# A change to a kernel

A Trainium2 kernel in raw Bass. Each change is traced through the code before it is run; then its result is given, and at the end why.

## The inputs

From the reference program:

~~~python
kernel_name = 'mk_dlrm_tower_d1_rec_r8_86a3d9'
~~~

The reference program's inputs, by name, type and shape:

~~~text
dense_ctx: float32 [2048, 16]
ids: int32 [2048, 27]
tbl_0: float32 [1000, 128]
tbl_1: float32 [125000, 128]
tbl_2: float32 [1000, 128]
tbl_3: float32 [1250, 128]
tbl_4: float32 [12500, 128]
tbl_5: float32 [1250, 128]
tbl_6: float32 [12500, 128]
tbl_7: float32 [1250, 128]
tbl_8: float32 [1250, 128]
tbl_9: float32 [1250, 128]
tbl_10: float32 [12500, 128]
tbl_11: float32 [1000, 128]
tbl_12: float32 [1000, 128]
tbl_13: float32 [1000, 128]
tbl_14: float32 [1250, 128]
tbl_15: float32 [12500, 128]
tbl_16: float32 [1250, 128]
tbl_17: float32 [1000, 128]
tbl_18: float32 [12500, 128]
tbl_19: float32 [1000, 128]
tbl_20: float32 [1000, 128]
tbl_21: float32 [12500, 128]
tbl_22: float32 [1250, 128]
tbl_23: float32 [1250, 128]
tbl_24: float32 [1000, 128]
tbl_25: float32 [1000, 128]
tbl_26: float32 [1000, 128]
W_top1: float32 [3823, 512]
b_top1: float32 [512]
W_top2: float32 [512, 256]
b_top2: float32 [256]
W_top3: float32 [256, 1]
~~~

## The kernel

This version passes the check below.

~~~python
from contextlib import ExitStack
import numpy as np
import concourse.bass as bass
from concourse import mybir
F32 = mybir.dt.float32
F32R = mybir.dt.float32r
ALU = mybir.AluOpType
ACT = mybir.ActivationFunctionType
P = 128
NF = 27
BATCH, DENSE, H1, H2 = 2048, 16, 512, 256
NC = BATCH // P
NPAIR = NF * (NF - 1) // 2
SHIFTS = NPAIR // NF
TAIL = NPAIR + DENSE + 1
KT = -(-TAIL // P)
KLAST = TAIL - (KT - 1) * P
NK = NF + KT
NT = NK + H2 * (H1 // P) // H1
GROUP = 4
NG = -(-NF // GROUP)
FP = 32
Q = P // FP
QUADS = P // (Q * Q)
SLOTS = 18
AHEAD = 6
LAST_GROUPS = {1: 1, 3: 2, 6: 3}
STAGE = 4
def features(g):
    return range(g * GROUP, min((g + 1) * GROUP, NF))
def mlp_tower(nc, t, out):
    ids = t["ids"].rearrange("(c p) f -> c p f", p=P)
    dense = t["dense_ctx"].rearrange("(c t j) d -> c j t d", t=FP, j=Q)
    with ExitStack() as ctx:
        def sb(name, shape, dt=F32):
            return ctx.enter_context(nc.sbuf_tensor(name, shape, dt))
        def psum(name, shape):
            return ctx.enter_context(nc.psum_tensor(name, shape, F32))
        def sem(name):
            return ctx.enter_context(nc.semaphore(name))
        w1h = sb("w1_high", [P, NK, H1], F32R)
        w1l = sb("w1_low", [P, NK, H1], F32R)
        xs = [sb(f"x_split{i}", [P, 2, P, FP], F32R) for i in range(2)]
        rows = sb("rows", [P, SLOTS, P])
        AW = (NF + SHIFTS) * NF
        arena = sb("arena", [P, max(AW + NF * FP, STAGE * H1)])
        w_stage = arena[:, 0:STAGE * H1].rearrange("p (s n) -> p s n", s=STAGE)
        d_feat = arena[:, 0:NF * FP].rearrange("p (g t) -> p g t", t=FP)
        full = arena[:, 0:AW].rearrange("p (g f) -> p g f", f=NF)
        d_samp = arena[:, AW:AW + NF * FP].rearrange("p (g f) -> p g f", f=FP)
        h1 = arena[:, AW:AW + H1]
        h2 = arena[:, AW:AW + H2]
        packed = sb("packed", [P, KT * P])
        th = sb("turned_high", [P, H1 // P, P], F32R)
        tl = sb("turned_low", [P, H1 // P, P], F32R)
        w2h = sb("w2_high", [P, H1 // P, H2], F32R)
        w2l = sb("w2_low", [P, H1 // P, H2], F32R)
        b2 = sb("b2", [P, H2])
        w3 = sb("w3", [P, H2])
        ident = sb("ident", [P, P])
        idx = [sb(f"idx{i}", [P, NF], t["ids"].dtype) for i in range(2)]
        y = sb("y", [P, NC])
        yt = arena[0:NC, AW:AW + P]
        acc = [psum(f"acc{i}", [P, H1]) for i in range(2)]
        xt = psum("x_turned_bank", [P, GROUP, P])
        gram = [psum(f"gram{i}", [P, Q, 2, P]) for i in range(2)]
        w_whole = [gram[s // 2][:, s % 2 * (Q // 2):(s % 2 + 1) * (Q // 2), :, :].rearrange("p i h b -> p (i h b)")
                   for s in range(STAGE)]
        misc = psum("misc", [P, H1])
        misc_turn = misc[:, :].rearrange("p (k b) -> p k b", b=P)
        gathered = [sem(f"gathered{s}") for s in range(SLOTS)]
        idx_in = [sem(f"idx_in{i}") for i in range(2)]
        w_in = [sem(f"w_in{s}") for s in range(STAGE)]
        w_high, w_low = sem("w_high"), sem("w_low")
        whole_act, whole_dve = sem("whole_act"), sem("whole_dve")
        ident_in, consts_in, cleared = sem("ident_in"), sem("consts_in"), sem("cleared")
        dense_in, slots_freed = sem("dense_in"), sem("slots_freed")
        x_turned, x_high, x_low = sem("x_turned"), sem("x_high"), sem("x_low")
        gram_done, gram_read = sem("gram_done"), sem("gram_read")
        gram_half = sem("gram_half")
        d_turned, full_done, pack_done = sem("d_turned"), sem("full_done"), sem("pack_done")
        pair_turned, pair_high, pair_low = sem("pair_turned"), sem("pair_high"), sem("pair_low")
        acc_done, h1_done = sem("acc_done"), sem("h1_done")
        h1_turned, h1t_high, h1t_low = sem("h1_turned"), sem("h1t_high"), sem("h1t_low")
        fc2_done, h2_done, y_done = sem("fc2_done"), sem("h2_done"), sem("y_done")
        y_turned, y_copied, stored = sem("y_turned"), sem("y_copied"), sem("stored")
        CONSTS = 2 * 16
        def tile_rows(k):
            return KLAST if k == NK - 1 else P
        def weights_before(g):
            return range((g - 1) * GROUP + AHEAD if g else 0, min(g * GROUP + AHEAD, NT))
        def whole_by_dve(k):
            return k % STAGE == STAGE - 1
        def wait_whole(engine, k):
            if whole_by_dve(k):
                engine.wait_ge(whole_dve, k // STAGE + 1)
            else:
                engine.wait_ge(whole_act, k - k // STAGE + 1)
        def split_tile(k):
            n = tile_rows(k)
            if k < NK:
                return w1h[0:n, k, :], w1l[0:n, k, :]
            ks = slice((k - NK) * (H1 // H2), (k - NK + 1) * (H1 // H2))
            return [w[:, ks, :].rearrange("p k n -> p (k n)") for w in (w2h, w2l)]
        def slot_of(par, f):
            n = par * NF + f
            return n % SLOTS, n // SLOTS
        USES = 2 * NF // SLOTS
        block = ctx.enter_context(nc.Block())
        @block.sync
        def _(sp):
            def load_ids(m, par, c):
                sp.dma_start(idx[par][:, :], ids[c]).then_inc(idx_in[par], 16)
            def load_dense(c):
                for j in range(Q):
                    sp.dma_start(packed[FP * j:FP * j + FP, NPAIR:NPAIR + DENSE],
                                 dense[c, j]).then_inc(dense_in, 16)
            load_ids(0, 0, 0)
            sp.dma_start(ident[:, :], t["ident"]).then_inc(ident_in, 16)
            load_ids(0, 1, 1)
            w2_tiles = t["W_top2"].rearrange("(t k p) n -> t p k n", p=P, k=H1 // H2)
            for k in range(NT):
                n, stage, a = tile_rows(k), w_stage[:, k % STAGE], (k - NF) * P
                if k >= STAGE:
                    sp.wait_ge(w_high, k - STAGE + 1)
                    wait_whole(sp, k - STAGE)
                if k < NF:
                    sp.dma_start(stage, t["w1"][k * P:(k + 1) * P]).then_inc(w_in[k % STAGE], 16)
                elif k < NK:
                    sp.dma_start(stage[0:n], t["w1_tail"][a:a + n]).then_inc(w_in[k % STAGE], 16)
                else:
                    sp.dma_start(stage.rearrange("p (k n) -> p k n", n=H2), w2_tiles[k - NK]).then_inc(w_in[k % STAGE], 16)
            sp.dma_start(b2[:, :], t["b_top2"].to_broadcast([P, H2])).then_inc(consts_in, 16)
            sp.dma_start(w3[:, :], t["W_top3"].to_broadcast([P, H2])).then_inc(consts_in, 16)
            sp.wait_ge(cleared, 1)
            load_dense(0)
            def chunk(m, par, last=False):
                c = 2 * m + par
                if not last:
                    sp.wait_ge(x_turned, (c + 1) * NF)
                    load_ids(m, par, c + 2)
                if not (last and par == 1):
                    sp.wait_ge(pair_turned, c + 1)
                    load_dense(c + 1)
            with sp.Fori(0, NC // 2 - 1) as m:
                for par in range(2):
                    chunk(m, par)
            for par in range(2):
                chunk(NC // 2 - 1, par, last=True)
            sp.wait_ge(y_copied, 1)
            sp.dma_start(out.rearrange("(c p) o -> c (p o)", p=P), yt).then_inc(stored, 16)
            sp.wait_ge(stored, 16)
        @block.gpsimd
        def _(pool):
            def gathers(m, par, first=False):
                pool.wait_ge(idx_in[par], 16 * (m + 1))
                for f in range(NF):
                    slot, _ = slot_of(par, f)
                    n = par * NF + f - SLOTS
                    if n >= 0 or not first:
                        pool.wait_ge(x_turned, m * (2 * NF) + n + 1)
                    if not first:
                        pool.sem_inc(slots_freed, 1)
                    nc.gpsimd.indirect_dma_start(
                        rows[:, slot, :], None, t[f"tbl_{f}"],
                        bass.IndirectOffsetOnAxis(ap=idx[par][:, f:f + 1], axis=0),
                    ).then_inc(gathered[slot], 16)
            for par in range(2):
                gathers(0, par, first=True)
            with pool.Fori(1, NC // 2) as m:
                for par in range(2):
                    gathers(m, par)
        @block.tensor
        def _(pe):
            def turn(m, par, f):
                slot, use = slot_of(par, f)
                pe.wait_ge(gathered[slot], (m * USES + use + 1) * 16)
                if f % GROUP == 0 and not (isinstance(m, int) and m == 0 and par == 0 and f == 0):
                    pe.wait_ge(x_low, (m * 2 + par) * NG + f // GROUP)
                nc.tensor.transpose(xt[:, f % GROUP, :], rows[:, slot, :], ident[:, :]).then_inc(x_turned, 1)
            def turn_group(m, par, g):
                for f in features(g):
                    turn(m, par, f)
            def fc1(m, par, fs, first=False):
                for f in fs:
                    if f == 0 and not first:
                        pe.wait_ge(h1_done, m * 2 + par - 1)
                    if f % GROUP == 0:
                        pe.wait_ge(x_low, (m * 2 + par) * NG + f // GROUP + 1)
                    if first and par == 0:
                        pe.wait_ge(w_low, f + 1)
                    xh, xl = xs[par][:, 0, :, f], xs[par][:, 1, :, f]
                    nc.tensor.matmul(acc[par][:, :], xh, w1h[:, f, :], start=f == 0, stop=False)
                    nc.tensor.matmul(acc[par][:, :], xh, w1l[:, f, :], start=False, stop=False)
                    nc.tensor.matmul(acc[par][:, :], xl, w1h[:, f, :], start=False, stop=False)
            def grams(m, par, q):
                if isinstance(m, int) and m == 0 and par == 0 and q < 2:
                    pe.wait_ge(cleared, 1)
                    pe.wait_ge(w_low, NT)
                else:
                    pe.wait_ge(gram_read, (m * 2 + par) * QUADS + q - 1)
                for i in range(Q):
                    s = (q * Q + i) * Q
                    mm = nc.tensor.matmul(gram[q % 2][:, i, :, :], xs[par][:, 0, s:s + Q, :],
                                          xs[par][:, :, s:s + Q, :], start=True, stop=True)
                mm.then_inc(gram_done, 1)
            def turn_pairs(m, par, c):
                pe.wait_ge(pack_done, c + 1)
                pe.wait_ge(dense_in, (c + 1) * (Q * 16))
                if not (isinstance(c, int) and c == 0):
                    pe.wait_ge(h2_done, c)
                for k in range(KT):
                    tr = nc.tensor.transpose(misc_turn[:, k, :], packed[:, k * P:(k + 1) * P], ident[:, :])
                tr.then_inc(pair_turned, 1)
            def fc1_pairs(m, par, c):
                pe.wait_ge(pair_high, c + 1)
                if isinstance(c, int) and c == 0:
                    pe.wait_ge(w_low, NK)
                size = [P] * (KT - 1) + [KLAST]
                for k, n in enumerate(size):
                    nc.tensor.matmul(acc[par][:, :], th[0:n, k, :], w1h[0:n, NF + k, :], start=False, stop=False)
                    nc.tensor.matmul(acc[par][:, :], th[0:n, k, :], w1l[0:n, NF + k, :], start=False, stop=False)
                pe.wait_ge(pair_low, c + 1)
                for k, n in enumerate(size):
                    mm = nc.tensor.matmul(acc[par][:, :], tl[0:n, k, :], w1h[0:n, NF + k, :],
                                          start=False, stop=k == KT - 1)
                mm.then_inc(acc_done, 1)
            def turn_h1(c):
                pe.wait_ge(h1_done, c + 1)
                for k in range(H1 // P):
                    tr = nc.tensor.transpose(misc_turn[:, k, :], h1[:, k * P:(k + 1) * P], ident[:, :])
                tr.then_inc(h1_turned, 1)
            def fc2(c, bank=misc):
                pe.wait_ge(h1t_high, c + 1)
                if bank is misc:
                    pe.wait_ge(h1t_low, c + 1)
                if isinstance(c, int) and c == 0:
                    pe.wait_ge(w_low, NT)
                for k in range(H1 // P):
                    nc.tensor.matmul(bank[:, 0:H2], th[:, k, :], w2h[:, k, :], start=k == 0, stop=False)
                    nc.tensor.matmul(bank[:, 0:H2], th[:, k, :], w2l[:, k, :], start=False, stop=False)
                if bank is not misc:
                    pe.wait_ge(h1t_low, c + 1)
                for k in range(H1 // P):
                    mm = nc.tensor.matmul(bank[:, 0:H2], tl[:, k, :], w2h[:, k, :], start=False, stop=k == H1 // P - 1)
                mm.then_inc(fc2_done, 1)
            def before(m, par):
                return (m, 0) if par else (m - 1, 1)
            def chunk(m, par, first=False, last=False):
                c = 2 * m + par
                pm, pp = before(m, par)
                for g in range(NG):
                    fs = features(g)
                    if g == 0 and not first:
                        turn_h1(c - 2)
                    if g < QUADS // 2:
                        grams(pm, pp, 2 * g)
                    ahead = (m, par, g + 1) if g + 1 < NG else (m, 1, 0) if par == 0 else (m + 1, 0, 0)
                    part = len(fs) - 2
                    if g >= QUADS // 2:
                        turn_group(*ahead)
                    fc1(m, par, fs[:part], first)
                    if g == 6:
                        fc1_pairs(pm, pp, c - 1)
                    if g < QUADS // 2:
                        turn_group(*ahead)
                    if g < QUADS // 2:
                        grams(pm, pp, 2 * g + 1)
                    if g == 1 and not first:
                        fc2(c - 2)
                    fc1(m, par, fs[part:], first)
                    if g == 5:
                        turn_pairs(pm, pp, c - 1)
            def first_chunk():
                turn_group(0, 0, 0)
                for g in range(NG):
                    fs, ahead = list(features(g)), list(features(g + 1)) if g + 1 < NG else []
                    for f in ahead[:2]:
                        turn(0, 0, f)
                    fc1(0, 0, fs[:1], first=True)
                    for f in ahead[2:]:
                        turn(0, 0, f)
                    fc1(0, 0, fs[1:], first=True)
                turn_group(0, 1, 0)
            def last_chunk():
                m, c = NC // 2 - 1, NC - 1
                turn_h1(c - 2)
                for q in range(QUADS):
                    grams(m, 0, q)
                    fc1(m, 1, [q])
                    if q in LAST_GROUPS:
                        turn_group(m, 1, LAST_GROUPS[q])
                    if q == 2:
                        fc2(c - 2)
                fc1(m, 1, [8, 9])
                turn_group(m, 1, 4)
                fc1(m, 1, [10, 11, 12])
                turn_pairs(m, 0, c - 1)
                fc1(m, 1, [13])
                turn_group(m, 1, 5)
                fc1_pairs(m, 0, c - 1)
                fc1(m, 1, [14])
                turn_h1(c - 1)
                turn_group(m, 1, 6)
                fc1(m, 1, [15, 16])
                pe.wait_ge(x_low, NC * NG)
                for q in range(QUADS):
                    grams(m, 1, q)
                    if q == 1:
                        fc2(c - 1)
                    elif q:
                        fc1(m, 1, [15 + q])
                fc1(m, 1, range(15 + QUADS, NF))
                turn_pairs(m, 1, c)
                fc1_pairs(m, 1, c)
                turn_h1(c)
                fc2(c, acc[0])
            pe.wait_ge(ident_in, 16)
            first_chunk()
            chunk(0, 1, first=True)
            with pe.Fori(1, NC // 2 - 1) as m:
                for par in range(2):
                    chunk(m, par)
            chunk(NC // 2 - 1, 0)
            last_chunk()
            pe.wait_ge(y_done, NC)
            nc.tensor.transpose(misc[0:NC, 0:P], y[:, :], ident[:, :]).then_inc(y_turned, 1)
        @block.scalar
        def _(act):
            def high(m, par, g):
                n = len(features(g))
                a = g * GROUP
                act.wait_ge(x_turned, (m * 2 + par) * NF + a + n)
                nc.scalar.copy(xs[par][:, 0, :, a:a + n], xt[:, 0:n, :].rearrange("p f s -> p s f")).then_inc(x_high, 1)
            def w_split(k):
                n = tile_rows(k)
                act.wait_ge(w_in[k % STAGE], 16 * (k // STAGE + 1))
                if not whole_by_dve(k):
                    if k >= STAGE:
                        act.wait_ge(w_low, k - STAGE + 1)
                    nc.scalar.copy(w_whole[k % STAGE][0:n], w_stage[0:n, k % STAGE, :]).then_inc(whole_act, 1)
                nc.scalar.copy(split_tile(k)[0], w_stage[0:tile_rows(k), k % STAGE, :]).then_inc(w_high, 1)
            def half_high(c, q):
                act.wait_ge(gram_done, c * QUADS + q + 1)
                if q == 0:
                    if isinstance(c, int) and c == 0:
                        act.wait_ge(w_low, NT)
                    else:
                        act.wait_ge(pack_done, c)
                for j in range(Q):
                    a = FP * j
                    d = d_feat[a:a + FP, :, q * Q:(q + 1) * Q]
                    nc.scalar.mul(d, gram[q % 2][a:a + FP, :, 0, a:a + NF].rearrange("p t g -> p g t"), 0.5).then_inc(gram_half, 1)
            def pack(c):
                act.wait_ge(full_done, 2 * (c + 1))
                if not (isinstance(c, int) and c == 0):
                    act.wait_ge(pair_turned, c)
                diagonals = bass.AP(full.tensor, full.offset + NF, [list(full.ap[0]), [NF, SHIFTS], [NF + 1, NF]])
                nc.scalar.copy(packed[:, 0:NPAIR].rearrange("p (k f) -> p k f", f=NF), diagonals).then_inc(pack_done, 1)
            def pairs_high(c):
                act.wait_ge(pair_turned, c + 1)
                nc.scalar.copy(th[:, 0:KT, :].rearrange("p k (t j) -> p k t j", j=Q),
                               misc_turn[:, 0:KT, :].rearrange("p k (j t) -> p k t j", j=Q)).then_inc(pair_high, 1)
            def relu1(par, c):
                act.wait_ge(acc_done, c + 1)
                nc.scalar.activation(h1, acc[par][:, :], ACT.Relu).then_inc(h1_done, 1)
            def h1_copy(c):
                act.wait_ge(h1_turned, c + 1)
                nc.scalar.copy(th[:, :, :], misc_turn).then_inc(h1t_high, 1)
            def chunk(m, par, first=False):
                c = 2 * m + par
                for g in range(NG):
                    if g == 0 and not first:
                        h1_copy(c - 2)
                    if g < QUADS // 2:
                        half_high(c - 1, 2 * g)
                    high(*((m, par, g + 1) if g + 1 < NG else (m, 1, 0) if par == 0 else (m + 1, 0, 0)))
                    if g < QUADS // 2:
                        half_high(c - 1, 2 * g + 1)
                    if g == 4:
                        pack(c - 1)
                    if g == 5:
                        pairs_high(c - 1)
                    if g == 6:
                        relu1(1 - par, c - 1)
            def first_chunk():
                for g in range(NG + 1):
                    for k in weights_before(g):
                        w_split(k)
                    high(*((0, 0, g) if g < NG else (0, 1, 0)))
            def last_chunk():
                m, c = NC // 2 - 1, NC - 1
                h1_copy(c - 2)
                for q in range(QUADS):
                    half_high(c - 1, q)
                    if q in LAST_GROUPS:
                        high(m, 1, LAST_GROUPS[q])
                pack(c - 1)
                high(m, 1, 4)
                pairs_high(c - 1)
                high(m, 1, 5)
                relu1(0, c - 1)
                h1_copy(c - 1)
                high(m, 1, 6)
                for q in range(QUADS):
                    half_high(c, q)
                pack(c)
                pairs_high(c)
                relu1(1, c)
                h1_copy(c)
            first_chunk()
            chunk(0, 1, first=True)
            with act.Fori(1, NC // 2 - 1) as m:
                for par in range(2):
                    chunk(m, par)
            chunk(NC // 2 - 1, 0)
            last_chunk()
        @block.vector
        def _(dve):
            def low(m, par, g):
                n = len(features(g))
                a = g * GROUP
                dve.wait_ge(x_high, (m * 2 + par) * NG + g + 1)
                nc.vector.tensor_tensor(xs[par][:, 1, :, a:a + n], xt[:, 0:n, :].rearrange("p f s -> p s f"),
                                        xs[par][:, 0, :, a:a + n].bitcast(F32),
                                        ALU.subtract).then_inc(x_low, 1)
            def w_split(k):
                n = tile_rows(k)
                if whole_by_dve(k):
                    dve.wait_ge(w_in[k % STAGE], 16 * (k // STAGE + 1))
                    if k >= STAGE:
                        dve.wait_ge(w_low, k - STAGE + 1)
                    nc.vector.tensor_copy(w_whole[k % STAGE][0:n], w_stage[0:n, k % STAGE, :]).then_inc(whole_dve, 1)
                wait_whole(dve, k)
                dve.wait_ge(w_high, k + 1)
                whole, (high, low_part) = w_whole[k % STAGE][0:n], split_tile(k)
                nc.vector.tensor_tensor(low_part, whole, high.bitcast(F32), ALU.subtract).then_inc(w_low, 1)
            def add_low(c, q):
                for j in range(Q):
                    a = FP * j
                    dve.wait_ge(gram_half, c * (QUADS * Q) + q * Q + j + 1)
                    d = d_feat[a:a + FP, :, q * Q:(q + 1) * Q]
                    ins = nc.vector.tensor_tensor(d, gram[q % 2][a:a + FP, :, 1, a:a + NF].rearrange("p t g -> p g t"), d, ALU.add)
                ins.then_inc(gram_read, 1)
            def fill_full(c):
                dve.wait_ge(gram_read, (c + 1) * QUADS)
                if not (isinstance(c, int) and c == 0):
                    dve.wait_ge(h2_done, c)
                    dve.wait_ge(y_done, c)
                nc.vector.transpose(d_samp.rearrange("p g f -> p (g f)"), d_feat.rearrange("p g t -> p (g t)")).then_inc(d_turned, 1)
                dve.wait_ge(d_turned, c + 1)
                for a, n in ((0, NF), (NF, SHIFTS)):
                    nc.vector.tensor_tensor(full[:, a:a + n, :], d_samp[:, 0:n, 0:NF],
                                            d_samp[:, 0:NF, 0:n].rearrange("p f g -> p g f"),
                                            ALU.add).then_inc(full_done, 1)
            def pairs_low(c):
                dve.wait_ge(pair_high, c + 1)
                nc.vector.tensor_tensor(tl[:, 0:KT, :].rearrange("p k (t j) -> p k t j", j=Q),
                                        misc_turn[:, 0:KT, :].rearrange("p k (j t) -> p k t j", j=Q),
                                        th[:, 0:KT, :].rearrange("p k (t j) -> p k t j", j=Q).bitcast(F32),
                                        ALU.subtract).then_inc(pair_low, 1)
            def h1_low(c):
                dve.wait_ge(h1t_high, c + 1)
                nc.vector.tensor_tensor(tl[:, :, :], misc_turn, th[:, :, :].bitcast(F32), ALU.subtract).then_inc(h1t_low, 1)
            def result(c, bank=misc):
                dve.wait_ge(fc2_done, c + 1)
                if isinstance(c, int) and c == 0:
                    dve.wait_ge(consts_in, CONSTS)
                nc.vector.tensor_tensor(h2, bank[:, 0:H2], b2[:, :], ALU.add).then_inc(h2_done, 1)
                dve.wait_ge(h2_done, c + 1)
                col = y[:, c:c + 1] if isinstance(c, int) else y[:, bass.ds(c, 1)]
                nc.vector.scalar_tensor_tensor(h2, h2, 0.0, w3[:, :], ALU.max, ALU.mult, accum_out=col).then_inc(y_done, 1)
            def chunk(m, par, first=False):
                c = 2 * m + par
                for g in range(NG):
                    if g == 0 and not first:
                        h1_low(c - 2)
                    if g < QUADS // 2:
                        add_low(c - 1, 2 * g)
                    low(*((m, par, g + 1) if g + 1 < NG else (m, 1, 0) if par == 0 else (m + 1, 0, 0)))
                    if g < QUADS // 2:
                        add_low(c - 1, 2 * g + 1)
                    if g == 1 and not first:
                        result(c - 2)
                    if g == 4:
                        fill_full(c - 1)
                    if g == 5:
                        pairs_low(c - 1)
            def first_chunk():
                for g in range(NG + 1):
                    for k in weights_before(g):
                        w_split(k)
                    low(*((0, 0, g) if g < NG else (0, 1, 0)))
            def last_chunk():
                m, c = NC // 2 - 1, NC - 1
                h1_low(c - 2)
                for q in range(QUADS):
                    add_low(c - 1, q)
                    if q in LAST_GROUPS:
                        low(m, 1, LAST_GROUPS[q])
                    if q == 2:
                        result(c - 2)
                fill_full(c - 1)
                low(m, 1, 4)
                pairs_low(c - 1)
                low(m, 1, 5)
                h1_low(c - 1)
                low(m, 1, 6)
                for q in range(QUADS):
                    add_low(c, q)
                    if q == 1:
                        result(c - 1)
                fill_full(c)
                pairs_low(c)
                h1_low(c)
                result(c, acc[0])
            for x in xs:
                for part in range(2):
                    nc.vector.memset(x[:, part, :, NF:FP].bitcast(F32), 0.0)
            nc.vector.memset(packed[:, NPAIR + DENSE:TAIL], 1.0)
            nc.vector.memset(packed[:, TAIL:], 0.0).then_inc(cleared, 1)
            first_chunk()
            chunk(0, 1, first=True)
            with dve.Fori(1, NC // 2 - 1) as m:
                for par in range(2):
                    chunk(m, par)
            chunk(NC // 2 - 1, 0)
            last_chunk()
            dve.wait_ge(y_turned, 1)
            nc.vector.tensor_copy(yt, misc[0:NC, 0:P]).then_inc(y_copied, 1)
def kernel(**inputs):
    import numpy as _np
    import concourse.bacc as _bacc
    from concourse import mybir as _mybir
    from concourse.bass_utils import run_bass_kernel_spmd as _run
    nc = _bacc.Bacc("TRN2", target_bir_lowering=False, num_devices=1, dynamic_dma_scratch_size=6144)
    given = {k: _np.ascontiguousarray(v) for k, v in inputs.items()}
    w1 = given.pop("W_top1")
    b1 = given.pop("b_top1")
    at = {}
    for i, j in zip(*_np.triu_indices(NF, k=1)):
        at[int(i), int(j)] = len(at)
    order = [at[min(f, (f + k) % NF), max(f, (f + k) % NF)] for k in range(1, SHIFTS + 1) for f in range(NF)]
    pair_rows = w1[NF * P:NF * P + NPAIR][_np.array(order)]
    given["w1"] = w1[:NF * P]
    given["w1_tail"] = _np.concatenate([pair_rows, w1[NF * P + NPAIR:], b1[None, :]], axis=0)
    given["b_top2"] = given["b_top2"].reshape(1, H2)
    given["W_top3"] = given["W_top3"].reshape(1, H2)
    given["ident"] = _np.eye(P, dtype=_np.float32)
    arrays, tensors = {}, {}
    for name, a in given.items():
        a = _np.ascontiguousarray(a)
        arrays[f"in_{name}_dram"] = a
        tensors[name] = nc.dram_tensor(f"in_{name}_dram", a.shape, _mybir.dt.from_np(a.dtype), kind="ExternalInput").ap()
    out = nc.dram_tensor("out_0_dram", (BATCH, 1), F32, kind="ExternalOutput").ap()
    mlp_tower(nc, tensors, out)
    r = _run(nc, [arrays], core_ids=[0])
    return r.results[0]["out_0_dram"]
~~~

## The check

Each version is built for the chip and then run in the instruction-level simulator with its race detector on. The run must end, and the outputs must be finite and agree with the reference within bounds. A version can fail by a data race, a semaphore race, a deadlock, NaN or inf, wrong values, a read of memory that it has not written, or a refusal by the build. The simulator fills memory that was never written with NaN and refuses most reads of bytes that still belong to an earlier tile.

## Change 1, to the kernel above

~~~diff
--- before.py
+++ after.py
@@ -22,8 +22,12 @@
 FP = 32
 Q = P // FP
 QUADS = P // (Q * Q)
-SLOTS = 18
+SLOTS = 9
 AHEAD = 6
+FETCHED = NF - 1
+FETCH_FROM = 3
+FETCHES = NC // 2 - FETCH_FROM
+IDS_AT_ONCE = 16
 LAST_GROUPS = {1: 1, 3: 2, 6: 3}
 STAGE = 4
 def features(g):
@@ -58,6 +62,8 @@
         b2 = sb("b2", [P, H2])
         w3 = sb("w3", [P, H2])
         ident = sb("ident", [P, P])
+        fetched = sb("fetched_rows", [P, FETCHES, P])
+        fetch_ids = sb("fetch_ids", [FETCHES, P], t["ids"].dtype)
         idx = [sb(f"idx{i}", [P, NF], t["ids"].dtype) for i in range(2)]
         y = sb("y", [P, NC])
         yt = arena[0:NC, AW:AW + P]
@@ -74,6 +80,8 @@
         w_high, w_low = sem("w_high"), sem("w_low")
         whole_act, whole_dve = sem("whole_act"), sem("whole_dve")
         ident_in, consts_in, cleared = sem("ident_in"), sem("consts_in"), sem("cleared")
+        fetch_ids_in, fetched_done = sem("fetch_ids_in"), sem("fetched_done")
+        fetched_rows = [sem(f"fetched_rows{n}") for n in range(FETCHES)]
         dense_in, slots_freed = sem("dense_in"), sem("slots_freed")
         x_turned, x_high, x_low = sem("x_turned"), sem("x_high"), sem("x_low")
         gram_done, gram_read = sem("gram_done"), sem("gram_read")
@@ -109,15 +117,20 @@
         block = ctx.enter_context(nc.Block())
         @block.sync
         def _(sp):
-            def load_ids(m, par, c):
-                sp.dma_start(idx[par][:, :], ids[c]).then_inc(idx_in[par], 16)
-            def load_dense(c):
-                for j in range(Q):
-                    sp.dma_start(packed[FP * j:FP * j + FP, NPAIR:NPAIR + DENSE],
-                                 dense[c, j]).then_inc(dense_in, 16)
-            load_ids(0, 0, 0)
+            def fetch(n):
+                for r in range(0, P, IDS_AT_ONCE):
+                    _, rows_of = nc.values_load_multi_w_load_instructions(
+                        fetch_ids[n:n + 1, r:r + IDS_AT_ONCE], engines=[mybir.EngineType.SP],
+                        min_val=0, max_val=t[f"tbl_{FETCHED}"].shape[0] - 1,
+                        skip_runtime_bounds_check_because="ids are row numbers of their tables")
+                    for i, row in enumerate(rows_of):
+                        sp.dma_start(fetched[r + i:r + i + 1, n, :],
+                                     t[f"tbl_{FETCHED}"][bass.ds(row, 1), :]).then_inc(fetched_rows[n], 16)
+                sp.wait_ge(fetched_rows[n], 16 * P)
+                sp.sem_inc(fetched_done, 1)
+            sp.dma_start(idx[0][:, :], ids[0]).then_inc(idx_in[0], 16)
             sp.dma_start(ident[:, :], t["ident"]).then_inc(ident_in, 16)
-            load_ids(0, 1, 1)
+            sp.dma_start(idx[1][:, :], ids[1]).then_inc(idx_in[1], 16)
             w2_tiles = t["W_top2"].rearrange("(t k p) n -> t p k n", p=P, k=H1 // H2)
             for k in range(NT):
                 n, stage, a = tile_rows(k), w_stage[:, k % STAGE], (k - NF) * P
@@ -132,27 +145,18 @@
                     sp.dma_start(stage.rearrange("p (k n) -> p k n", n=H2), w2_tiles[k - NK]).then_inc(w_in[k % STAGE], 16)
             sp.dma_start(b2[:, :], t["b_top2"].to_broadcast([P, H2])).then_inc(consts_in, 16)
             sp.dma_start(w3[:, :], t["W_top3"].to_broadcast([P, H2])).then_inc(consts_in, 16)
-            sp.wait_ge(cleared, 1)
-            load_dense(0)
-            def chunk(m, par, last=False):
-                c = 2 * m + par
-                if not last:
-                    sp.wait_ge(x_turned, (c + 1) * NF)
-                    load_ids(m, par, c + 2)
-                if not (last and par == 1):
-                    sp.wait_ge(pair_turned, c + 1)
-                    load_dense(c + 1)
-            with sp.Fori(0, NC // 2 - 1) as m:
-                for par in range(2):
-                    chunk(m, par)
-            for par in range(2):
-                chunk(NC // 2 - 1, par, last=True)
+            odd = t["ids"].rearrange("(m s p) f -> m s p f", s=2, p=P)
+            sp.dma_start(fetch_ids[:, :], odd[FETCH_FROM:, 1, :, FETCHED],
+                         allow_slow_non_contiguous=True).then_inc(fetch_ids_in, 16)
+            sp.wait_ge(fetch_ids_in, 16)
+            for n in range(FETCHES):
+                fetch(n)
             sp.wait_ge(y_copied, 1)
             sp.dma_start(out.rearrange("(c p) o -> c (p o)", p=P), yt).then_inc(stored, 16)
             sp.wait_ge(stored, 16)
         @block.gpsimd
         def _(pool):
-            def gathers(m, par, first=False):
+            def gathers(m, par, first=False, but=()):
                 pool.wait_ge(idx_in[par], 16 * (m + 1))
                 for f in range(NF):
                     slot, _ = slot_of(par, f)
@@ -161,26 +165,38 @@
                         pool.wait_ge(x_turned, m * (2 * NF) + n + 1)
                     if not first:
                         pool.sem_inc(slots_freed, 1)
+                    if f in but:
+                        pool.sem_inc(gathered[slot], 16)
+                        continue
                     nc.gpsimd.indirect_dma_start(
                         rows[:, slot, :], None, t[f"tbl_{f}"],
                         bass.IndirectOffsetOnAxis(ap=idx[par][:, f:f + 1], axis=0),
                     ).then_inc(gathered[slot], 16)
             for par in range(2):
                 gathers(0, par, first=True)
-            with pool.Fori(1, NC // 2) as m:
+            with pool.Fori(1, FETCH_FROM) as m:
                 for par in range(2):
                     gathers(m, par)
+            with pool.Fori(FETCH_FROM, NC // 2) as m:
+                gathers(m, 0)
+                gathers(m, 1, but=(FETCHED,))
         @block.tensor
         def _(pe):
-            def turn(m, par, f):
+            def turn(m, par, f, by_fetch=False):
                 slot, use = slot_of(par, f)
-                pe.wait_ge(gathered[slot], (m * USES + use + 1) * 16)
+                source = rows[:, slot, :]
+                if by_fetch and par == 1 and f == FETCHED:
+                    n = m - FETCH_FROM
+                    pe.wait_ge(fetched_done, n + 1)
+                    source = fetched[:, n, :]
+                else:
+                    pe.wait_ge(gathered[slot], (m * USES + use + 1) * 16)
                 if f % GROUP == 0 and not (isinstance(m, int) and m == 0 and par == 0 and f == 0):
                     pe.wait_ge(x_low, (m * 2 + par) * NG + f // GROUP)
-                nc.tensor.transpose(xt[:, f % GROUP, :], rows[:, slot, :], ident[:, :]).then_inc(x_turned, 1)
-            def turn_group(m, par, g):
+                nc.tensor.transpose(xt[:, f % GROUP, :], source, ident[:, :]).then_inc(x_turned, 1)
+            def turn_group(m, par, g, by_fetch=False):
                 for f in features(g):
-                    turn(m, par, f)
+                    turn(m, par, f, by_fetch)
             def fc1(m, par, fs, first=False):
                 for f in fs:
                     if f == 0 and not first:
@@ -246,7 +262,7 @@
                 mm.then_inc(fc2_done, 1)
             def before(m, par):
                 return (m, 0) if par else (m - 1, 1)
-            def chunk(m, par, first=False, last=False):
+            def chunk(m, par, first=False, by_fetch=False):
                 c = 2 * m + par
                 pm, pp = before(m, par)
                 for g in range(NG):
@@ -258,12 +274,12 @@
                     ahead = (m, par, g + 1) if g + 1 < NG else (m, 1, 0) if par == 0 else (m + 1, 0, 0)
                     part = len(fs) - 2
                     if g >= QUADS // 2:
-                        turn_group(*ahead)
+                        turn_group(*ahead, by_fetch)
                     fc1(m, par, fs[:part], first)
                     if g == 6:
                         fc1_pairs(pm, pp, c - 1)
                     if g < QUADS // 2:
-                        turn_group(*ahead)
+                        turn_group(*ahead, by_fetch)
                     if g < QUADS // 2:
                         grams(pm, pp, 2 * g + 1)
                     if g == 1 and not first:
@@ -301,7 +317,7 @@
                 fc1_pairs(m, 0, c - 1)
                 fc1(m, 1, [14])
                 turn_h1(c - 1)
-                turn_group(m, 1, 6)
+                turn_group(m, 1, 6, by_fetch=True)
                 fc1(m, 1, [15, 16])
                 pe.wait_ge(x_low, NC * NG)
                 for q in range(QUADS):
@@ -318,15 +334,25 @@
             pe.wait_ge(ident_in, 16)
             first_chunk()
             chunk(0, 1, first=True)
-            with pe.Fori(1, NC // 2 - 1) as m:
+            with pe.Fori(1, FETCH_FROM) as m:
                 for par in range(2):
                     chunk(m, par)
+            for m in range(FETCH_FROM, NC // 2 - 1):
+                for par in range(2):
+                    chunk(m, par, by_fetch=True)
             chunk(NC // 2 - 1, 0)
             last_chunk()
             pe.wait_ge(y_done, NC)
             nc.tensor.transpose(misc[0:NC, 0:P], y[:, :], ident[:, :]).then_inc(y_turned, 1)
         @block.scalar
         def _(act):
+            def load_ids(par, c):
+                act.wait_ge(x_turned, (c - 1) * NF)
+                act.dma_start(idx[par][:, :], ids[c]).then_inc(idx_in[par], 16)
+            def load_dense(c):
+                for j in range(Q):
+                    act.dma_start(packed[FP * j:FP * j + FP, NPAIR:NPAIR + DENSE],
+                                  dense[c, j]).then_inc(dense_in, 16)
             def high(m, par, g):
                 n = len(features(g))
                 a = g * GROUP
@@ -367,7 +393,7 @@
             def h1_copy(c):
                 act.wait_ge(h1_turned, c + 1)
                 nc.scalar.copy(th[:, :, :], misc_turn).then_inc(h1t_high, 1)
-            def chunk(m, par, first=False):
+            def chunk(m, par, first=False, last=False):
                 c = 2 * m + par
                 for g in range(NG):
                     if g == 0 and not first:
@@ -381,13 +407,19 @@
                         pack(c - 1)
                     if g == 5:
                         pairs_high(c - 1)
+                        load_dense(c)
+                        if not last:
+                            load_ids(par, c + 2)
                     if g == 6:
                         relu1(1 - par, c - 1)
             def first_chunk():
+                act.wait_ge(cleared, 1)
+                load_dense(0)
                 for g in range(NG + 1):
                     for k in weights_before(g):
                         w_split(k)
                     high(*((0, 0, g) if g < NG else (0, 1, 0)))
+                load_ids(0, 2)
             def last_chunk():
                 m, c = NC // 2 - 1, NC - 1
                 h1_copy(c - 2)
@@ -398,6 +430,7 @@
                 pack(c - 1)
                 high(m, 1, 4)
                 pairs_high(c - 1)
+                load_dense(c)
                 high(m, 1, 5)
                 relu1(0, c - 1)
                 h1_copy(c - 1)
@@ -413,7 +446,7 @@
             with act.Fori(1, NC // 2 - 1) as m:
                 for par in range(2):
                     chunk(m, par)
-            chunk(NC // 2 - 1, 0)
+            chunk(NC // 2 - 1, 0, last=True)
             last_chunk()
         @block.vector
         def _(dve):
~~~

### Trace

1. The diff in order.
   - Constants: `SLOTS` goes from 18 to 9. `FETCHED`=26, `FETCH_FROM`=3, `FETCHES`=8-3=5 and `IDS_AT_ONCE`=16 are new.
   - SBUF: `fetched` [128,5,128] and `fetch_ids` [5,128] are added, and `rows` is halved.
   - Semaphores: `fetch_ids_in`, `fetched_done` and five `fetched_rows` are added; nine `gathered` go.
   - SP: the id and dense loop is removed, and `fetch(n)` is added with register-addressed row copies.
   - Pool: the loop splits at m=3, and `but=(FETCHED,)` replaces one gather by `pool.sem_inc(gathered[slot], 16)`.
   - PE: `turn` may read `fetched`. The loop runs m=1..2, then m=3..6 unrolled.
   - ACT: `load_ids` and `load_dense` are issued from here.

2. Space. `rows` falls from 18*512=9216 to 4608 bytes. `fetched` adds 5*512=2560 and `fetch_ids` adds 512 for 4-byte ids (1024 for 8-byte). The total shrinks. Semaphores: -9+2+5=-2. Both close.

3. Slot arithmetic. `USES = 2 * NF // SLOTS` is 54//9=6, exact, so slot n%9 and use n//9 stay continuous over m. First trip: par 0, f=0..8 has n=-9..-1 and no wait. At f=9, n=0, the wait is `x_turned` >= 1, the transpose that read slot 0. At par 1, f=0, n=18 and the wait is 19. For m=1, f=0, n=-9 and the wait is 54-9+1=46: global index 45 used slot 0, and its transpose makes the count 46. Each slot has one gather in flight, so a wait on `gathered[slot]` cannot be filled by a later gather.

4. Can nine slots starve PE into a deadlock? PE consumes features in the order Pool issues them. Each Pool wait on `x_turned` names a transpose nine places earlier, whose own waits are on its gather, or on `fetched_done` for a fetched row, and on `x_low`. `x_low` depends on ACT and DVE, not on Pool running farther ahead. Likely no cycle closes.

5. The skipped gather, m=3, par 1, f=26. Index 53, slot 8, use 5. Pool waits for `x_turned` >= 162+44+1=207, then adds 16 to `gathered[8]`. The preceding PE wait on this semaphore is for index 44, value (18+4+1)*16=368, and that transpose is the one making `x_turned` 207. So the increment to 384 comes after the wait for 368 has passed. The next gather is m=4, f=8: Pool waits for 216-1+1=216 and raises the count to 400. PE waits for (24+0+1)*16=400, which needs both.
   Could PE transpose feature 26 before Pool's increment? Yes, since it reads `fetched`, but its next wait is still 400. At m=7 the sum ends at 768 with no later wait.
   The Trainium skill's DMA page advises dedicating one semaphore to DMA, zero at first DMA use and waited on in multiples of 16. This one starts at zero and stays in multiples of 16. The mixed producer is ordered, though a builder objection to it cannot be excluded from the printed lines.

6. Who reads `fetched`, and when? PE's unrolled m=3..6 with par=1 turns groups 1..6 of (m,1), so f=26 uses n=0..3 and waits for `fetched_done` >= 1..4. At par=1, g=6 the ahead group is (m+1,0,0), not affected. `last_chunk` calls `turn_group(m, 1, 6, by_fetch=True)` with m=7, giving n=4 and a wait for 5. The register loop m=1..2 leaves `by_fetch` False, and Pool's first loop gathers all 27 for those. Pool's second loop covers m=3..7, so producer and consumer agree.

7. Contents. `odd[3:, 1, :, 26]` is [5,128]: m=3+n, s=1, so batch rows (2m+1)*128+p, chunk 2m+1. Partition r+i of `fetched[:, n, :]` gets row id r+i, r=0,16,...,112. All 128 partitions are written. The id load waits `fetch_ids_in` >= 16 before any register load, and the destination has five partitions, matching `fetch_ids[n:n+1,...]`. The source has a strided last dimension: 640 one-element descriptors, under the 65,535 limit per engine stated by the Trainium skill's DMA page.

8. Completion of the fetch. 128 copies each add 16 to `fetched_rows[n]`, all in flight together. Does a partial count mislead? The sole wait is `16 * P`=2048, the full total, so every copy has landed. `sp.sem_inc(fetched_done, 1)` follows that wait; it signals data already waited for. Each n has its own semaphore.

9. Operands of the fetch. The copy is [1,128] fp32 from DRAM into SBUF on SP, a plain HWDGE copy. `bass.ds(row, 1)` is bounded by `max_val` = rows-1. Sixteen row values live at once per batch; 40 batches are straight-line. Whether the register allocator fits sixteen plus address temporaries is not shown.

10. Ids from ACT. SP loads ids[0] and ids[1]. After `first_chunk`, `load_ids(0, 2)` waits `x_turned` >= 27: all chunk 0 gathers have completed, so `idx[0]` is free. Chunk(0,1), g=5 loads 3 after waiting for 54; loop m=1..6 loads 4..15; `chunk(7, 0, last=True)` loads none. Each parity totals eight loads, so `idx_in` reaches 128, matching Pool's wait at m=7. In the middle, m=3, par 1: `load_ids(1, 9)` waits for 216, which includes feature 26 from `fetched`. Pool no longer reads `idx[1]` column 26 there, and columns 0..25 were gathered before their transposes. The overwrite is ordered. Pool's `idx_in[1]` wait precedes those gathers, so the next increment is also ordered after it.

11. Can these ACT waits block? At g=5 ACT has already run `high(m, par, 6)`, which waited for the same count (c+1)*27. After `first_chunk`, `high(0,1,0)` waited for 31. Both are already met.

12. Dense from ACT. `load_dense(0)` follows `cleared` >= 1, raised by DVE before any wait of its own. `load_dense(c)` follows `pairs_high(c - 1)`, which waits `pair_turned` >= c, the last reader of `packed` for chunk c-1. Calls: 0; 1; 2..13; 14; 15 in `last_chunk`. The 16 loads give `dense_in` 64*(c+1) for `turn_pairs`. Could chunk c+1's increments satisfy chunk c's wait? No: the next load needs `pair_turned` c+1, after that wait. `pack` writes columns 0..350, the DMA 351..366 and the memsets 367 onward, so they do not overlap.

13. Removed SP block. Its waits on `x_turned` and `pair_turned` now live on ACT as in steps 10 and 12. SP's final wait on `y_copied` remains, and nothing waits on a semaphore only the removed loop raised.

14. PE split. m=3..6 with integer `m` reaches `isinstance` tests only for m==0 or c==0, none true. `grams(2, 1, q)` at m=3 waits for `gram_read` 5*8+q-1, the same value as the register form. The loop bounds join without a gap.

15. Weighing. The riskiest new access is the fetched tile for feature 26 together with the substitute increment on `gathered[8]`. The first is closed by `pe.wait_ge(fetched_done, n + 1)` after `sp.wait_ge(fetched_rows[n], 16 * P)`; the second by Pool's wait on `x_turned` before `pool.sem_inc`. The remaining doubt is the builder: registers for sixteen row values, and the mixed semaphore. The forecast is a pass.

Verdict before the run: it passes the check (chance of passing: 86 in 100).

### Result

The version failed with a data race.

~~~text
RaceCondition: Single-core race (core 0)
READ(b2) without proper synchronization with prior op WRITE(b2) that updates consts_in to 16, but this READ only waited on consts_in >= 0. The prior op is SDMA packets on HWDGE queue of SP (qSPDynamicHW) engines 0,1,2,3,4,5,6,7,8,9,10,11,12,13,14,15 (#35 on engine 0).
Prior Instruction I-143 :  SP DMACopy out=[dt.float32@b2_set:[[256, 128], [1, 256]]] in=[dt.float32@in_b_top2_dram_set:[[0, 128], [1, 256]]] queue=qSPDynamicHW mode=Copy oob_is_err=True cce_op=AluOpType.bypass single_packet=False ant_dge_precooked=True  update:S[consts_in]+=16
Current Instruction I-9972 : DVE TensorTensor wait:S[fc2_done]>=R[DVE_tmp_9891] out=[dt.float32@arena_set+1080:[[2048, 128], [1, 256]]] in=[dt.float32@misc_set:[[512, 128], [1, 256]], dt.float32@b2_set:[[256, 128], [1, 256]]] op=AluOpType.add  update:S[h2_done]++1
~~~

## Trying a fix

DVE I-9972 is the add in `result`; it reads `b2` with no wait on `consts_in` (>= 0), while SP I-143 writes it. The guard `isinstance(c, int) and c == 0` never holds there: `result(0)` is reached only as `result(c - 2)` in the loop from m=1, where `c` is a register expression. The old order came from SP's queue: `load_dense(0)` followed the `b2` and `w3` copies, both using 16 engines, and its strongly ordered increments led through `dense_in`, PE and `fc2_done` to DVE. Moving `load_dense` to ACT cut that path. A repair needs `consts_in` >= 32 before the first `result`, covering `w3` too. One wait before DVE's loop does it, once. The like guard in `fc2` is covered by the `w_low` wait in `grams`.

~~~diff
--- before.py
+++ after.py
@@ -498,6 +498,4 @@
             def result(c, bank=misc):
                 dve.wait_ge(fc2_done, c + 1)
-                if isinstance(c, int) and c == 0:
-                    dve.wait_ge(consts_in, CONSTS)
                 nc.vector.tensor_tensor(h2, bank[:, 0:H2], b2[:, :], ALU.add).then_inc(h2_done, 1)
                 dve.wait_ge(h2_done, c + 1)
@@ -555,4 +553,5 @@
             first_chunk()
             chunk(0, 1, first=True)
+            dve.wait_ge(consts_in, CONSTS)
             with dve.Fori(1, NC // 2 - 1) as m:
                 for par in range(2):
~~~

The wait for 32 counts both constant copies in full and stands before every `result` in DVE's program order. It cannot deadlock: SP issues those copies after the weight loop, which needs only splits that `first_chunk` has finished. No space or semaphore is added. The failing run stopped at the first `result`, so the fetched rows, the `fetched_done` hand-over and Pool's mixed `gathered[8]` increments at m=3 may still hide a fault; their counts add up. Chance of passing: 85 in 100.

The patched version stopped with an error in the simulator.

~~~text
RuntimeError: Attempt to update semaphore #108 gathered8 but it's being used by a software dma
~~~

### A second try, on top of the first

The `b2` race is gone; the run now reaches a fault it hid. The message, from the simulator, refuses an update of semaphore #108 `gathered8` while a software DMA uses it. Pool's `indirect_dma_start` raises `gathered[8]`, and `pool.sem_inc(gathered[slot], 16)`, added for the feature left out at `par` 1, f=26, raises it too (index 53, 53 % 9 = 8). Step 5 ordered the two producers, yet left a builder objection open; the ordering does not help. The increment must go, and PE's waits must count one less for each feature left out before them. That touches slot 8 only, from m=4: f=8 then waits for (24+0+1-1)*16 = 384, and the last, m=7 and use 4, for 688, the sum of 18+25 gathers.

~~~diff
--- before.py
+++ after.py
@@ -167,5 +167,4 @@
                         pool.sem_inc(slots_freed, 1)
                     if f in but:
-                        pool.sem_inc(gathered[slot], 16)
                         continue
                     nc.gpsimd.indirect_dma_start(
@@ -191,5 +190,6 @@
                     source = fetched[:, n, :]
                 else:
-                    pe.wait_ge(gathered[slot], (m * USES + use + 1) * 16)
+                    left_out = m - FETCH_FROM if isinstance(m, int) and m > FETCH_FROM and slot == slot_of(1, FETCHED)[0] else 0
+                    pe.wait_ge(gathered[slot], (m * USES + use + 1 - left_out) * 16)
                 if f % GROUP == 0 and not (isinstance(m, int) and m == 0 and par == 0 and f == 0):
                     pe.wait_ge(x_low, (m * 2 + par) * NG + f // GROUP)
~~~

Only software DMAs now raise `gathered[8]`. Each gather still follows Pool's `x_turned` wait, so the one before it was waited for. PE's register loop turns at most (3, 0) groups 0, before any feature is left out; every later m is a Python integer, so the correction applies. The risk left is in the fetched rows: register loads, 128 row copies in flight, and the `fetched_done` hand-over, which the stopped runs may not have reached. Chance of passing: 84 in 100.

The patched version passed the check.

The run confirms the patched version as a whole under the check; no run tested the change to `gathered[8]` alone, nor was it run on a chip. It cures both faults and keeps the change except the substitute increment. DVE's wait stands somewhat before the first `result`. "Each gather still follows Pool's `x_turned` wait" is false of the first nine gathers, where `n` is negative and `first` is set; their slots are still unused.

## Why change 1 failed

By the Trainium skill's DMA page, an SDMA engine's semaphore increment lands only after that engine's earlier writes, across its queues. In the passing kernel PE's wait for 64 on `dense_in` therefore covered `b2` and `w3` too. Now ACT may issue the dense loads while SP is still in the weight loop, so the same wait covers neither.

The second fault has its own rule: the simulator refuses an engine's `sem_inc` on a semaphore that a software DMA is using, even one ordered by waits. Leaving out a gather, with no other software DMA in its place, therefore lowers the consumer's count instead.

On a chip the read of `b2` is equally unordered. The distance in time makes stale data unlikely, but that is not run and no page guarantees it.

The trace in hindsight. Step 13 is where the trace missed the race: "nothing waits on a semaphore only the removed loop raised". The sentence is true as written, but taking it as enough assumed that a removed DMA's ordering is worth only its own semaphore. Step 12 checked `packed` and `dense_in` for the move to ACT and did not ask what else the old `dense_in` wait had covered.

No step visited `result`, since its text did not change. Its guard could have been run by hand: `first=True` skips the call, the loop passes a register, and the later integer calls have `c` of 12 or more. Step 14 examined the same kind of `isinstance` test for PE's unrolled part only.

Step 5 had the counts right and named the mixed producers, and step 15 kept them as a doubt. That doubt came true, though in the simulator and not in the build. Step 5 took zero at the start and multiples of 16 as meeting most of the advice, while the word that decided was "dedicating". The patched version removes the increment, and its lower counts show that the substitute was not needed for the design.

To carry over. When DMAs move from one issuing queue to another, list the earlier DMAs on the old queue and find, for each reader of their data, a wait that actually executes. A wait guarded by `isinstance(c, int) and c == 0` has to be traced to a call that meets it, or to another wait that covers the same data, as the `w_low` wait in `grams` does for `fc2`. When a software DMA is left out, lower the waits on its semaphore; do not raise it from an engine's `sem_inc`.
